# Start-up and pipeline reordering in a mixture-conditioned FFN kernel: shorter attention split, chunk split across Vector and Pool, earlier x_lo, finer projection interleave

A Trainium2 kernel in raw Bass, reviewed for correctness before it was run.

## The reference

~~~python
import numpy as np
import jax
import jax.numpy as jnp
def _softmax(x, axis=-1):
    return jax.nn.softmax(x, axis=axis)
def _gelu(x):
    return jax.nn.gelu(x, approximate=True)
def _silu(x):
    return jax.nn.silu(x)
def _sigmoid(x):
    return jax.nn.sigmoid(x)
def _layernorm(x, axis=-1, eps=1e-05):
    m = jnp.mean(x, axis=axis, keepdims=True)
    v = jnp.var(x, axis=axis, keepdims=True)
    return (x - m) / jnp.sqrt(v + eps)
def _scatter_add(tgt, idx, src, axis=0):
    return tgt.at[idx].add(src)
def _segment_sum(src, seg, n):
    return jax.ops.segment_sum(src, seg, n)
kernel_name = 'mk_adaln_ffn_d1_seqx_r8_f8005f'
def setup_inputs(seed: int=0):
    np.random.seed(seed)
    _w = jnp.asarray
    def _rec_inputs():
        import jax
        import jax.numpy as jnp
        _rk = jax.random.key(seed)
        x = -0.000125 + 0.9999 * jax.random.normal(jax.random.fold_in(_rk, 1), (128, 32, 512), jnp.float32)
        _lenS = 32 - jax.random.randint(jax.random.fold_in(_rk, 7), (128,), 0, max(1, 32 // 4) + 1, jnp.int32)
        _lenS2 = 32 - jax.random.randint(jax.random.fold_in(_rk, 8), (128,), 0, max(1, 32 // 4) + 1, jnp.int32)
        cond_128 = 0.0061147 + 1.02565 * jax.random.normal(jax.random.fold_in(_rk, 11), (128, 128), jnp.float32)
        return (x, cond_128)
    x, cond_128 = _rec_inputs()
    def _L0_cond_setup():
        import jax, jax.numpy as jnp
        import numpy as np
        K = 8
        T = 1.0
        D_EMBD = 128
        IN_C = 32
        OUT_C = 32
        BS = 32
        H = 512
        HID = 128
        key = jax.random.key(seed)
        ks = jax.random.split(key, 10)
        s = lambda fan_in: 1.0 / np.sqrt(fan_in)
        return {'x': jax.random.normal(ks[0], (BS, IN_C, H), dtype=jnp.float32), 'embedding': jax.random.normal(ks[1], (BS, D_EMBD), dtype=jnp.float32), 'W0': jax.random.normal(ks[2], (D_EMBD, HID), dtype=jnp.float32) * s(D_EMBD), 'b0': jnp.zeros((HID,), dtype=jnp.float32), 'W1': jax.random.normal(ks[3], (HID, HID), dtype=jnp.float32) * s(HID), 'b1': jnp.zeros((HID,), dtype=jnp.float32), 'W2': jax.random.normal(ks[4], (HID, K), dtype=jnp.float32) * s(HID), 'b2': jnp.zeros((K,), dtype=jnp.float32), 'weight': jax.random.normal(ks[5], (K, OUT_C, IN_C, 1), dtype=jnp.float32) * s(IN_C), 'bias_k': jax.random.normal(ks[6], (K, OUT_C), dtype=jnp.float32) * 0.1}
    _L0_cond_all = _L0_cond_setup()
    _L0_cond_in = {k: v for k, v in _L0_cond_all.items() if k in ('W0', 'b0', 'W1', 'b1', 'W2', 'b2', 'weight', 'bias_k')}
    del _L0_cond_all
    def _L0_ffn_setup():
        import jax, jax.numpy as jnp
        import numpy as np
        def sparsemax(z):
            E = z.shape[-1]
            z_sorted = -jnp.sort(-z, axis=-1)
            z_cum = jnp.cumsum(z_sorted, axis=-1)
            k = jnp.arange(1, E + 1, dtype=z.dtype)
            support = 1.0 + k * z_sorted > z_cum
            k_z = jnp.sum(support, axis=-1, keepdims=True)
            tau_sum = jnp.take_along_axis(z_cum, k_z.astype(jnp.int32) - 1, axis=-1)
            tau = (tau_sum - 1.0) / k_z.astype(z.dtype)
            return jnp.maximum(z - tau, 0.0)
        key = jax.random.key(seed)
        ks = jax.random.split(key, 6)
        B, S, D_IN, D_OUT, E, R = (8, 256, 512, 512, 8, 16)
        x = jax.random.normal(ks[0], (B, S, D_IN), dtype=jnp.float32)
        W_base = jax.random.normal(ks[1], (D_OUT, D_IN), dtype=jnp.float32) * D_IN ** (-0.5)
        b_base = jax.random.normal(ks[2], (D_OUT,), dtype=jnp.float32) * 0.01
        W_router = jax.random.normal(ks[3], (E, D_IN), dtype=jnp.float32) * D_IN ** (-0.5)
        b_router = jnp.zeros((E,), dtype=jnp.float32)
        lora_A = jax.random.normal(ks[4], (E, D_IN, R), dtype=jnp.float32) * D_IN ** (-0.5)
        lora_B = jnp.zeros((E, R, D_OUT), dtype=jnp.float32)
        return {'x': x, 'W_base': W_base, 'b_base': b_base, 'W_router': W_router, 'b_router': b_router, 'lora_A': lora_A, 'lora_B': lora_B}
    _L0_ffn_all = _L0_ffn_setup()
    _L0_ffn_in = {k: v for k, v in _L0_ffn_all.items() if k in ('W_base', 'b_base', 'W_router', 'b_router', 'lora_A', 'lora_B')}
    del _L0_ffn_all
    return {'x': x, 'cond_128': cond_128, 'L0_cond_W0': _L0_cond_in['W0'], 'L0_cond_b0': _L0_cond_in['b0'], 'L0_cond_W1': _L0_cond_in['W1'], 'L0_cond_b1': _L0_cond_in['b1'], 'L0_cond_W2': _L0_cond_in['W2'], 'L0_cond_b2': _L0_cond_in['b2'], 'L0_cond_weight': _L0_cond_in['weight'], 'L0_cond_bias_k': _L0_cond_in['bias_k'], 'L0_ffn_W_base': _L0_ffn_in['W_base'], 'L0_ffn_b_base': _L0_ffn_in['b_base'], 'L0_ffn_W_router': _L0_ffn_in['W_router'], 'L0_ffn_b_router': _L0_ffn_in['b_router'], 'L0_ffn_lora_A': _L0_ffn_in['lora_A'], 'L0_ffn_lora_B': _L0_ffn_in['lora_B']}
def reference(x, cond_128, L0_cond_W0, L0_cond_b0, L0_cond_W1, L0_cond_b1, L0_cond_W2, L0_cond_b2, L0_cond_weight, L0_cond_bias_k, L0_ffn_W_base, L0_ffn_b_base, L0_ffn_W_router, L0_ffn_b_router, L0_ffn_lora_A, L0_ffn_lora_B):
    import jax
    import jax.numpy as jnp
    def _L0_cond_ref(x, embedding, W0, b0, W1, b1, W2, b2, weight, bias_k):
        import jax, jax.numpy as jnp
        import numpy as np
        K = 8
        T = 1.0
        D_EMBD = 128
        IN_C = 32
        OUT_C = 32
        BS = 32
        H = 512
        HID = 128
        h = jax.nn.gelu(embedding @ W0 + b0, approximate=False)
        h = jax.nn.gelu(h @ W1 + b1, approximate=False)
        att = jax.nn.softmax((h @ W2 + b2) / T, axis=-1)
        agg_w = jnp.einsum('bk,koi->boi', att, weight[..., 0])
        agg_b = att @ bias_k
        out = jnp.einsum('boi,bih->boh', agg_w, x) + agg_b[:, :, None]
        return out
    def _L0_ffn_ref(x, W_base, b_base, W_router, b_router, lora_A, lora_B):
        import jax, jax.numpy as jnp
        import numpy as np
        def sparsemax(z):
            E = z.shape[-1]
            z_sorted = -jnp.sort(-z, axis=-1)
            z_cum = jnp.cumsum(z_sorted, axis=-1)
            k = jnp.arange(1, E + 1, dtype=z.dtype)
            support = 1.0 + k * z_sorted > z_cum
            k_z = jnp.sum(support, axis=-1, keepdims=True)
            tau_sum = jnp.take_along_axis(z_cum, k_z.astype(jnp.int32) - 1, axis=-1)
            tau = (tau_sum - 1.0) / k_z.astype(z.dtype)
            return jnp.maximum(z - tau, 0.0)
        base_out = jnp.einsum('bsd,od->bso', x, W_base) + b_base
        logits = jnp.einsum('bsd,ed->bse', x, W_router) + b_router
        weights = sparsemax(logits)
        h = jnp.einsum('bsd,edr->bser', x, lora_A)
        expert_out = jnp.einsum('bser,bse,ero->bso', h, weights, lora_B)
        return base_out + expert_out
    x = x + _L0_ffn_ref(_L0_cond_ref(x, cond_128, L0_cond_W0, L0_cond_b0, L0_cond_W1, L0_cond_b1, L0_cond_W2, L0_cond_b2, L0_cond_weight, L0_cond_bias_k), L0_ffn_W_base, L0_ffn_b_base, L0_ffn_W_router, L0_ffn_b_router, L0_ffn_lora_A, L0_ffn_lora_B)
    return x
_drawn_inputs = setup_inputs
def setup_inputs(seed=0):
    import zlib
    import numpy as np
    out = dict(_drawn_inputs(seed))
    spreads = {'L0_cond_b0': (0.0, 0.562),
     'L0_cond_b1': (0.0, 0.318),
     'L0_cond_b2': (0.0, 0.302),
     'L0_ffn_b_router': (0.0, 0.655),
     'L0_ffn_lora_B': (0.0, 0.1)}
    factors = {'L0_ffn_b_base': 6.151}
    for name, (base, spread) in spreads.items():
        noise = np.random.default_rng([zlib.crc32(name.encode()), seed]).standard_normal(out[name].shape)
        drawn = base * np.exp(spread * noise) if base else spread * noise
        out[name] = jnp.asarray(drawn.astype(out[name].dtype))
    for name, factor in factors.items():
        out[name] = (out[name] * factor).astype(out[name].dtype)
    return out
~~~

## The kernel before

This version passed the check below.

~~~python
from contextlib import ExitStack
import concourse.bass as bass
from concourse import mybir
F32 = mybir.dt.float32
F32R = mybir.dt.float32r
ALU = mybir.AluOpType
ACT = mybir.ActivationFunctionType
AX_X = mybir.AxisListType.X
P = 128
CH = 32
SPT = P // CH
def adaln_ffn_program(nc: bass.Bass, x, cond, wk, proj, b_row, lora_b, consts, out):
    TOK, D = x.shape
    TILES = TOK // P
    C = D // P
    B = TOK // CH
    K = wk.shape[0] // 4
    HALF = proj.shape[1] // C // 2
    E = 8
    ER = lora_b.shape[0]
    R = ER // E
    BH, HH, EH = D // 2, ER // 2, E // 2
    assert HALF == BH + HH + EH and ER == P
    OG = P // CH
    NG = CH // OG
    EARLY = 8
    FIRST, LAST = 2, TILES - 2
    AHEAD = 8
    ctx = ExitStack()
    with ctx:
        def sb(name, shape, dt=F32):
            return ctx.enter_context(nc.sbuf_tensor(name, shape, dt))
        def sem(name):
            return ctx.enter_context(nc.semaphore(name))
        xs = sb("xs", [P, TILES, D])
        x_hi = sb("x_hi", [P, 2, D], F32R)
        x_lo = sb("x_lo", [P, 2, D], F32R)
        agg = sb("agg", [P, TILES, 2, CH], F32R)
        agg_f = sb("agg_f", [P, TILES, CH])
        mixm = sb("mixm", [P, 2, 2, SPT, CH], F32R)
        y_hi = sb("y_hi", [P, 2, C, P], F32R)
        y_lo = sb("y_lo", [P, 2, C, P], F32R)
        y_tmp = sb("y_tmp", [P, C, P])
        proj_raw = sb("proj_raw", [P, C, 2, HALF])
        proj_hi = sb("proj_hi", [P, C, 2, HALF], F32R)
        proj_lo = sb("proj_lo", [P, C, 2, HALF], F32R)
        lb_raw = sb("lb_raw", [P, D])
        lb_hi = sb("lb_hi", [P, D], F32R)
        lb_lo = sb("lb_lo", [P, D], F32R)
        csum = sb("csum", [P, 2, HALF])
        ones_r = sb("ones_r", [P, P], F32R)
        ones8 = sb("ones8", [P, E])
        b_base = sb("b_base", [P, D])
        ab_row = sb("ab_row", [P, 2, D])
        warm = sb("warm", [P, 1])
        cond_sb = sb("cond_sb", [P, cond.shape[1]])
        const_sb = sb("const_sb", [P, consts.shape[1]])
        wk_raw = sb("wk_raw", [4 * K, wk.shape[1]])
        wk_hi = sb("wk_hi", [4 * K, wk.shape[1]], F32R)
        wk_st = sb("wk_st", [4 * K, wk.shape[1]], F32R)
        h0 = sb("h0", [P, B])
        h1 = sb("h1", [P, B])
        lg = sb("lg", [B, K])
        nmx = sb("nmx", [B, 1])
        ex = sb("ex", [B, K])
        esum = sb("esum", [B, 1])
        rsum = sb("rsum", [B, 1])
        att = sb("att", [B, K])
        att_hi = sb("att_hi", [B, K], F32R)
        att_st = sb("att_st", [B, 4, K])
        attT = sb("attT", [4 * K, B], F32R)
        abias = sb("abias", [P, TILES, 1])
        zb = sb("zb", [P, TILES, E])
        z = sb("z", [P, 2, E])
        zs = sb("zs", [P, 2, E])
        cs = sb("cs", [P, 2, E])
        tk = sb("tk", [P, 2, E])
        tau = sb("tau", [P, 2])
        wgt = sb("wgt", [P, 2, E])
        hb = sb("hb", [P, 2, ER])
        g = sb("g", [P, 2, ER])
        gT_hi = sb("gT_hi", [P, 2, P], F32R)
        gT_lo = sb("gT_lo", [P, 2, P], F32R)
        at = 0
        def columns(n, tile):
            nonlocal at
            at += n
            return tile[:, at - n:at]
        embT, w0, w1, w2, b2, b_router, b0, b1 = (columns(n, cond_sb) for n in (B, P, P, K, K, E, 1, 1))
        at = 0
        ident, inv_k, neg_lo = (columns(n, const_sb) for n in (P, E, 1))
        psA = ctx.enter_context(nc.psum_tensor("psA", [P, 4, 512], F32))
        psB = ctx.enter_context(nc.psum_tensor("psB", [P, 4, 512], F32))
        ps_y = psA[:, 0:2, :].rearrange("p b (c m n) -> p (b c) m n", c=C // 2, m=2)
        def ps_gT(p):
            return psA[:, 2 + p, 0:P]
        def ps_out(p):
            return psB[:, 2 * p:2 * p + 2, :]
        ps_h0, ps_h1, ps_lg = psA[:, 2, 0:B], psA[:, 3, 0:B], psA[:, 2, 128:128 + K]
        ps_attT, ps_abias = psA[0:4 * K, 3, 128:128 + B], psA[:, 2, 256:256 + B]
        ps_csum = psB[:, 0:2, 0:HALF]
        ps_agg = psB[:, 2:4, :].rearrange("p c (g b) -> p (c g) b", b=B)
        cond_in, wk_in, b_row_in, const_in, lb_in = (sem(n) for n in ("cond_in", "wk_in", "b_row_in", "const_in", "lb_in"))
        proj_in = [sem(f"proj_in{c}") for c in range(C)]
        warm_set, exp_loaded = sem("warm_set"), sem("exp_loaded")
        x_in = [sem("x_in_even"), sem("x_in_odd")]
        stored = sem("stored")
        ones_set = sem("ones_set")
        h0_mm, h0_done, h1_mm, h1_done, lg_mm = (sem(n) for n in ("h0_mm", "h0_done", "h1_mm", "h1_done", "lg_mm"))
        soft, exp_done, att_stacked = sem("soft"), sem("exp_done"), sem("att_stacked")
        att_mm, attT_done, abias_mm, abias_done = (sem(n) for n in ("att_mm", "attT_done", "abias_mm", "abias_done"))
        wk_hi_done, wk_st_done = sem("wk_hi_done"), sem("wk_st_done")
        mixm_zeroed, agg_f_act, agg_f_dve = sem("mixm_zeroed"), sem("agg_f_act"), sem("agg_f_dve")
        proj_hi_done, csum_mm, csum_done = (sem(n) for n in ("proj_hi_done", "csum_mm", "csum_done"))
        proj_lo_done = [sem(f"proj_lo_done{c}") for c in range(C)]
        lb_hi_done, lb_lo_done = sem("lb_hi_done"), sem("lb_lo_done")
        zb_part, zb_done = sem("zb_part"), sem("zb_done")
        agg_mm, agg_hi_done, agg_lo_done = sem("agg_mm"), sem("agg_hi_done"), sem("agg_lo_done")
        x_hi_done, x_lo_done, xb_done, xab_done = (sem(n) for n in ("x_hi_done", "x_lo_done", "xb_done", "xab_done"))
        mixm_done, ab_row_done, y_tmp_done = sem("mixm_done"), sem("ab_row_done"), sem("y_tmp_done")
        y_mm, y_hi_done, y_lo_done = sem("y_mm"), sem("y_hi_done"), sem("y_lo_done")
        proj_mm, g_done, gT_mm, gT_hi_done, gT_lo_done = (sem(n) for n in ("proj_mm", "g_done", "gT_mm", "gT_hi_done", "gT_lo_done"))
        out_mm, out_done = sem("out_mm"), sem("out_done")
        z_done, zs_done, cs_done, tk_done, tau_done, wgt_done, hb_done = (sem(n) for n in ("z_done", "zs_done", "cs_done", "tk_done", "tau_done", "wgt_done", "hb_done"))
        x_t = x.rearrange("(t p) d -> t p d", p=P)
        out_t = out.rearrange("(t p) d -> t p d", p=P)
        def landed(t, p):
            return (t - p) * 8 + 16
        block = ctx.enter_context(nc.Block())
        @block.sync
        def _(sp):
            def load(t, p, first=False):
                if not first:
                    sp.wait_ge(x_in[p], landed(t, p) - 16)
                sp.dma_start(xs[:, t, :], x_t[t]).then_inc(x_in[p], 16)
            def store(t):
                sp.wait_ge(out_done, t + 1)
                sp.dma_start(out_t[t], xs[:, t, :]).then_inc(stored, 16)
            sp.dma_start(cond_sb[:, :], cond).then_inc(cond_in, 16)
            sp.dma_start(wk_raw[:, :], wk).then_inc(wk_in, 16)
            sp.dma_start(const_sb[:, :], consts).then_inc(const_in, 16)
            load(0, 0, first=True)
            for c in range(C):
                sp.dma_start(proj_raw[:, c, :, :], proj[:, c * 2 * HALF:(c + 1) * 2 * HALF]
                             .rearrange("p (h n) -> p h n", h=2)).then_inc(proj_in[c], 16)
            load(1, 1, first=True)
            sp.dma_start(lb_raw[:, :], lora_b).then_inc(lb_in, 16)
            sp.dma_start(b_base[:, :], b_row.broadcast_to([P, D])).then_inc(b_row_in, 16)
            with sp.Fori(2, AHEAD - 1, 2) as t:
                load(t, 0)
                load(t + 1, 1)
            with sp.Fori(0, TILES - AHEAD - 1, 2) as t:
                load(t + AHEAD, 0)
                load(t + AHEAD + 1, 1)
                store(t)
                store(t + 1)
            with sp.Fori(TILES - AHEAD, TILES) as t:
                store(t)
            sp.wait_ge(stored, 16 * TILES)
        @block.gpsimd
        def _(pool):
            nc.gpsimd.memset(warm[:, :], 0.0).then_inc(warm_set, 1)
            nc.gpsimd.memset(ones_r[:, :].bitcast(F32), 1.0).then_inc(ones_set, 1)
            nc.gpsimd.memset(ones8[:, :], 1.0).then_inc(ones_set, 1)
            nc.gpsimd.memset(mixm[:, :, :, :, :].bitcast(F32), 0.0).then_inc(mixm_zeroed, 1)
            def lo_x(t, p):
                nc.gpsimd.tensor_tensor(x_lo[:, p, :], xs[:, t, :], x_hi[:, p, :].bitcast(F32),
                                        ALU.subtract).then_inc(x_lo_done, 1)
            def residual(t, p):
                nc.gpsimd.tensor_tensor(xs[:, t, :], xs[:, t, :], ab_row[:, p, :], ALU.add).then_inc(xb_done, 1)
                pool.wait_ge(b_row_in, 16)
                pool.wait_ge(xb_done, t + 1)
                nc.gpsimd.tensor_tensor(xs[:, t, :], xs[:, t, :], b_base[:, :], ALU.add).then_inc(xab_done, 1)
            def split_and_add(t, p):
                pool.wait_ge(x_hi_done, t + 1)
                pool.wait_ge(y_mm, t - 1)
                pool.wait_ge(ab_row_done, t + 1)
                lo_x(t, p)
                residual(t, p)
            pool.wait_ge(x_hi_done, 1)
            lo_x(0, 0)
            pool.wait_ge(proj_hi_done, C)
            nc.gpsimd.tensor_tensor(proj_lo[:, C - 1, :, :], proj_raw[:, C - 1, :, :],
                                    proj_hi[:, C - 1, :, :].bitcast(F32), ALU.subtract).then_inc(proj_lo_done[C - 1], 1)
            pool.wait_ge(x_hi_done, 2)
            lo_x(1, 1)
            pool.wait_ge(lb_hi_done, 1)
            nc.gpsimd.tensor_tensor(lb_lo[:, :], lb_raw[:, :], lb_hi[:, :].bitcast(F32), ALU.subtract).then_inc(lb_lo_done, 1)
            pool.wait_ge(ab_row_done, 1)
            residual(0, 0)
            pool.wait_ge(ab_row_done, 2)
            residual(1, 1)
            with pool.Fori(2, TILES - 1, 2) as t:
                split_and_add(t, 0)
                split_and_add(t + 1, 1)
        @block.scalar
        def _(act):
            def hi_x(t, p, first=False):
                act.wait_ge(x_in[p], landed(t, p))
                if not first:
                    act.wait_ge(y_mm, t - 1)
                nc.scalar.copy(x_hi[:, p, :], xs[:, t, :]).then_inc(x_hi_done, 1)
            def hi_y(t, p):
                act.wait_ge(y_mm, t + 1)
                nc.scalar.copy(y_hi[:, p, :, :], ps_y[:, :, 0, :]).then_inc(y_hi_done, 1)
            def spread_mix(t, p, first=False):
                if not first:
                    act.wait_ge(y_mm, t - 1)
                for s in range(SPT):
                    q = slice(CH * s, CH * s + CH)
                    cp = nc.scalar.copy(mixm[q, p, :, s, :], agg[q, t, :, :].bitcast(F32))
                cp.then_inc(mixm_done, 1)
            def scale_csum(t, p, first=False):
                if not first:
                    act.wait_ge(xab_done, t - 1)
                nc.scalar.activation(ab_row[:, p, :].rearrange("p (h n) -> p h n", h=2), csum[:, :, 0:BH],
                                     ACT.Copy, scale=abias[:, t, :]).then_inc(ab_row_done, 1)
            def hi_gT(t, p):
                act.wait_ge(gT_mm, t + 1)
                nc.scalar.copy(gT_hi[:, p, :], ps_gT(p)).then_inc(gT_hi_done, 1)
            act.wait_ge(warm_set, 1)
            nc.scalar.activation(warm[:, :], warm[:, :], ACT.Gelu).then_inc(exp_loaded, 1)
            act.wait_ge(cond_in, 16)
            act.wait_ge(h0_mm, 1)
            nc.scalar.activation(h0[:, :], ps_h0, ACT.Gelu, bias=b0).then_inc(h0_done, 1)
            act.wait_ge(h1_mm, 1)
            nc.scalar.activation(h1[:, :], ps_h1, ACT.Gelu, bias=b1).then_inc(h1_done, 1)
            act.wait_ge(exp_loaded, 1)
            nc.scalar.activation(warm[:, :], warm[:, :], ACT.Exp).then_inc(exp_loaded, 1)
            act.wait_ge(soft, 2)
            nc.scalar.activation(ex[:, :], lg[:, :], ACT.Exp, bias=nmx[:, :],
                                 accum_out=esum[:, :]).then_inc(exp_done, 1)
            hi_x(0, 0, first=True)
            def lay_out_agg(tiles):
                for j in range(OG // 2):
                    for s in range(SPT):
                        cp = nc.scalar.copy(agg_f[CH * s:CH * s + CH, tiles, :].rearrange("p t (g j) -> p j t g", j=OG)[:, j],
                                            ps_agg[CH * j:CH * j + CH].rearrange("p g (t s) -> p s t g", s=SPT)[:, s, tiles])
                cp.then_inc(agg_f_act, 1)
            def hi_agg(tiles, n):
                act.wait_ge(agg_f_act, n)
                act.wait_ge(agg_f_dve, n)
                nc.scalar.copy(agg[:, tiles, 0, :], agg_f[:, tiles, :]).then_inc(agg_hi_done, 1)
            act.wait_ge(agg_mm, 1)
            lay_out_agg(slice(0, EARLY))
            hi_agg(slice(0, EARLY), 1)
            act.wait_ge(mixm_zeroed, 1)
            act.wait_ge(agg_lo_done, 1)
            spread_mix(0, 0, first=True)
            spread_mix(1, 1, first=True)
            for c in range(C):
                act.wait_ge(proj_in[c], 16)
                nc.scalar.copy(proj_hi[:, c, :, :], proj_raw[:, c, :, :]).then_inc(proj_hi_done, 1)
            hi_x(1, 1, first=True)
            lay_out_agg(slice(EARLY, TILES))
            hi_agg(slice(EARLY, TILES), 2)
            act.wait_ge(lb_in, 16)
            nc.scalar.copy(lb_hi[:, :], lb_raw[:, :]).then_inc(lb_hi_done, 1)
            hi_y(0, 0)
            hi_y(1, 1)
            act.wait_ge(csum_done, 1)
            act.wait_ge(abias_done, SPT)
            scale_csum(0, 0, first=True)
            scale_csum(1, 1, first=True)
            hi_x(2, 0)
            scale_csum(2, 0)
            hi_x(3, 1)
            scale_csum(3, 1)
            spread_mix(2, 0)
            spread_mix(3, 1)
            act.wait_ge(agg_lo_done, 2)
            def step(t, p, y_more=True, x_more=True):
                if y_more:
                    hi_y(t + 2, p)
                if x_more:
                    hi_x(t + 4, p)
                    scale_csum(t + 4, p)
                hi_gT(t, p)
                if x_more:
                    spread_mix(t + 4, p)
            with act.Fori(0, TILES - 5, 2) as t:
                step(t, 0)
                step(t + 1, 1)
            step(TILES - 4, 0, x_more=False)
            step(TILES - 3, 1, x_more=False)
            step(TILES - 2, 0, y_more=False, x_more=False)
            step(TILES - 1, 1, y_more=False, x_more=False)
        @block.vector
        def _(dve):
            dve.wait_ge(wk_in, 16)
            nc.vector.tensor_copy(wk_hi[:, :], wk_raw[:, :]).then_inc(wk_hi_done, 1)
            dve.wait_ge(wk_hi_done, 1)
            dve.wait_ge(const_in, 16)
            nc.vector.scalar_tensor_tensor(wk_st[:, :], wk_hi[:, :].bitcast(F32), neg_lo[0:4 * K], wk_raw[:, :],
                                           ALU.mult, ALU.add).then_inc(wk_st_done, 1)
            dve.wait_ge(lg_mm, 1)
            nc.vector.tensor_tensor(lg[:, :], ps_lg, b2, ALU.add).then_inc(soft, 1)
            dve.wait_ge(soft, 1)
            nc.vector.tensor_reduce(nmx[:, :], lg[:, :], AX_X, ALU.max, negate=True).then_inc(soft, 1)
            dve.wait_ge(exp_done, 1)
            nc.vector.reciprocal(rsum[:, :], esum[:, :]).then_inc(soft, 1)
            dve.wait_ge(soft, 3)
            nc.vector.tensor_scalar(att[:, :], ex[:, :], rsum[:, :], None, ALU.mult).then_inc(soft, 1)
            dve.wait_ge(soft, 4)
            nc.vector.tensor_copy(att_hi[:, :], att[:, :]).then_inc(soft, 1)
            dve.wait_ge(soft, 5)
            nc.vector.tensor_copy(att_st[:, 0:2, :], att_hi[:, :].bitcast(F32).unsqueeze(1).broadcast_to([B, 2, K])
                                  ).then_inc(att_stacked, 1)
            nc.vector.tensor_tensor(att_st[:, 2:4, :], att[:, :].unsqueeze(1).broadcast_to([B, 2, K]),
                                    att_hi[:, :].bitcast(F32).unsqueeze(1).broadcast_to([B, 2, K]),
                                    ALU.subtract).then_inc(att_stacked, 1)
            dve.wait_ge(att_mm, 1)
            nc.vector.tensor_copy(attT[:, :], ps_attT).then_inc(attT_done, 1)
            def lay_out_agg(tiles):
                for j in range(OG // 2, OG):
                    for s in range(SPT):
                        cp = nc.vector.tensor_copy(agg_f[CH * s:CH * s + CH, tiles, :].rearrange("p t (g j) -> p j t g", j=OG)[:, j],
                                                   ps_agg[CH * j:CH * j + CH].rearrange("p g (t s) -> p s t g", s=SPT)[:, s, tiles])
                cp.then_inc(agg_f_dve, 1)
            def lo_agg(tiles, n):
                dve.wait_ge(agg_hi_done, n)
                nc.vector.tensor_tensor(agg[:, tiles, 1, :], agg_f[:, tiles, :], agg[:, tiles, 0, :].bitcast(F32),
                                        ALU.subtract).then_inc(agg_lo_done, 1)
            dve.wait_ge(agg_mm, 1)
            lay_out_agg(slice(0, EARLY))
            lo_agg(slice(0, EARLY), 1)
            dve.wait_ge(abias_mm, 1)
            for s in range(SPT):
                q = slice(CH * s, CH * s + CH)
                nc.vector.tensor_copy(abias[q, :, 0], ps_abias[q].rearrange("p (t s) -> p s t", s=SPT)[:, s]).then_inc(abias_done, 1)
            for c in range(C - 1):
                dve.wait_ge(proj_hi_done, c + 1)
                nc.vector.tensor_tensor(proj_lo[:, c, :, :], proj_raw[:, c, :, :], proj_hi[:, c, :, :].bitcast(F32),
                                        ALU.subtract).then_inc(proj_lo_done[c], 1)
            def lo_y(t, p, part):
                if part == 0:
                    dve.wait_ge(y_hi_done, t + 1)
                    nc.vector.tensor_tensor(y_tmp[:, :, :], ps_y[:, :, 0, :], y_hi[:, p, :, :].bitcast(F32),
                                            ALU.subtract).then_inc(y_tmp_done, 1)
                else:
                    dve.wait_ge(y_tmp_done, t + 1)
                    nc.vector.tensor_tensor(y_lo[:, p, :, :], ps_y[:, :, 1, :], y_tmp[:, :, :], ALU.add).then_inc(y_lo_done, 1)
            lay_out_agg(slice(EARLY, TILES))
            lo_y(0, 0, 0)
            lo_y(0, 0, 1)
            dve.wait_ge(csum_mm, 1)
            nc.vector.tensor_copy(csum[:, :, :], ps_csum).then_inc(csum_done, 1)
            lo_agg(slice(EARLY, TILES), 2)
            lo_y(1, 1, 0)
            lo_y(1, 1, 1)
            dve.wait_ge(abias_done, SPT)
            dve.wait_ge(csum_done, 1)
            for h in range(2):
                zh = zb[:, :, EH * h:EH * h + EH]
                nc.vector.tensor_tensor(zh, abias[:, :, :].broadcast_to([P, TILES, EH]),
                                        csum[:, h, BH + HH:HALF].unsqueeze(1).broadcast_to([P, TILES, EH]),
                                        ALU.mult).then_inc(zb_part, 1)
            dve.wait_ge(zb_part, 2)
            nc.vector.tensor_tensor(zb[:, :, :], zb[:, :, :], b_router.unsqueeze(1).broadcast_to([P, TILES, E]),
                                    ALU.add).then_inc(zb_done, 1)
            dve.wait_ge(zb_done, 1)
            dve.wait_ge(ones_set, 2)
            def route(t, p):
                ps = ps_out(p)
                dve.wait_ge(proj_mm, t + 1)
                nc.vector.tensor_tensor(z[:, p, :].rearrange("p (h e) -> p h e", h=2), ps[:, :, BH + HH:HALF],
                                        zb[:, t, :].rearrange("p (h e) -> p h e", h=2), ALU.add).then_inc(z_done, 1)
                dve.wait_ge(z_done, t + 1)
                nc.vector.scalar_tensor_tensor(hb[:, p, :].rearrange("p (h n) -> p h n", h=2), csum[:, :, BH:BH + HH],
                                               abias[:, t, :], ps[:, :, BH:BH + HH],
                                               ALU.mult, ALU.add).then_inc(hb_done, 1)
                nc.vector.max(zs[:, p, :], z[:, p, :]).then_inc(zs_done, 1)
                dve.wait_ge(zs_done, t + 1)
                nc.vector.tensor_tensor_scan(cs[:, p, :], ones8[:, :], zs[:, p, :], -1.0, ALU.mult, ALU.add).then_inc(cs_done, 1)
                dve.wait_ge(cs_done, t + 1)
                nc.vector.tensor_tensor(tk[:, p, :], cs[:, p, :], inv_k, ALU.mult).then_inc(tk_done, 1)
                dve.wait_ge(tk_done, t + 1)
                nc.vector.tensor_reduce(tau[:, p:p + 1], tk[:, p, :], AX_X, ALU.max).then_inc(tau_done, 1)
                dve.wait_ge(tau_done, t + 1)
                nc.vector.tensor_scalar(wgt[:, p, :], z[:, p, :], tau[:, p:p + 1], 0.0,
                                        ALU.subtract, ALU.max).then_inc(wgt_done, 1)
                dve.wait_ge(hb_done, t + 1)
                dve.wait_ge(wgt_done, t + 1)
                nc.vector.tensor_tensor(g[:, p, :].rearrange("p (e r) -> p e r", e=E),
                                        hb[:, p, :].rearrange("p (e r) -> p e r", e=E),
                                        wgt[:, p, :].unsqueeze(2).broadcast_to([P, E, R]), ALU.mult).then_inc(g_done, 1)
            def lo_gT(t, p):
                dve.wait_ge(gT_hi_done, t + 1)
                nc.vector.tensor_tensor(gT_lo[:, p, :], ps_gT(p), gT_hi[:, p, :].bitcast(F32),
                                        ALU.subtract).then_inc(gT_lo_done, 1)
            def finish(t, p):
                dve.wait_ge(xab_done, t + 1)
                dve.wait_ge(out_mm, t + 1)
                nc.vector.tensor_tensor(xs[:, t, :].rearrange("p (h n) -> p h n", h=2), ps_out(p)[:, :, 0:BH],
                                        xs[:, t, :].rearrange("p (h n) -> p h n", h=2), ALU.add).then_inc(out_done, 1)
            def step(t, p, y_more=True):
                route(t, p)
                if y_more:
                    lo_y(t + 2, p, 0)
                lo_gT(t, p)
                if y_more:
                    lo_y(t + 2, p, 1)
                finish(t, p)
            with dve.Fori(0, LAST - 1, 2) as t:
                step(t, 0)
                step(t + 1, 1)
            step(LAST, 0, y_more=False)
            step(LAST + 1, 1, y_more=False)
        @block.tensor
        def _(pe):
            pe.wait_ge(cond_in, 16)
            nc.tensor.matmul(ps_h0, w0, embT, start=True, stop=True).then_inc(h0_mm, 1)
            pe.wait_ge(h0_done, 1)
            nc.tensor.matmul(ps_h1, w1, h0[:, :], start=True, stop=True).then_inc(h1_mm, 1)
            pe.wait_ge(h1_done, 1)
            nc.tensor.matmul(ps_lg, h1[:, :], w2, start=True, stop=True).then_inc(lg_mm, 1)
            pe.wait_ge(att_stacked, 2)
            pe.wait_ge(const_in, 16)
            nc.tensor.transpose(ps_attT, att_st[:, :, :].rearrange("b c k -> b (c k)"), ident).then_inc(att_mm, 1)
            pe.wait_ge(attT_done, 1)
            pe.wait_ge(wk_st_done, 1)
            for n in range(NG):
                mm = nc.tensor.matmul(ps_agg[:, n, :], wk_st[:, n * P:(n + 1) * P], attT[:, :], start=True, stop=True)
            mm.then_inc(agg_mm, 1)
            nc.tensor.matmul(ps_abias, wk_st[:, NG * P:], attT[:, :], start=True, stop=True).then_inc(abias_mm, 1)
            def mix(t, p, before=True):
                if before:
                    pe.wait_ge(y_lo_done, t)
                pe.wait_ge(mixm_done, t + 1)
                pe.wait_ge(x_lo_done, t + 1)
                mh = mixm[:, p, :, :, :].rearrange("p h s o -> p (h s o)")
                for c in range(C):
                    xh, xl = x_hi[:, p, c * P:(c + 1) * P], x_lo[:, p, c * P:(c + 1) * P]
                    nc.tensor.matmul(ps_y[:, c, :, :].rearrange("p m n -> p (m n)"), xh, mh, start=True, stop=True)
                    mm = nc.tensor.matmul(ps_y[:, c, 1, :], xl, mh[:, 0:P], start=False, stop=True, skip_group_check=True)
                mm.then_inc(y_mm, 1)
            def project(p, chunks):
                for c in chunks:
                    for n, (a, b) in enumerate(((y_hi, proj_hi), (y_hi, proj_lo), (y_lo, proj_hi))):
                        for h in range(2):
                            mm = nc.tensor.matmul(ps_out(p)[:, h, 0:HALF], a[:, p, c, :], b[:, c, h, :],
                                                  start=(c == 0 and n == 0), stop=(c == C - 1 and n == 2))
                return mm
            def transpose_g(t, p):
                pe.wait_ge(g_done, t + 1)
                nc.tensor.transpose(ps_gT(p), g[:, p, :], ident).then_inc(gT_mm, 1)
            def lora_out(t, p):
                pe.wait_ge(gT_lo_done, t + 1)
                for n, (a, b) in enumerate(((gT_hi, lb_hi), (gT_hi, lb_lo), (gT_lo, lb_hi))):
                    for h in range(2):
                        mm = nc.tensor.matmul(ps_out(p)[:, h, 0:BH], a[:, p, :], b[:, h * BH:(h + 1) * BH],
                                              start=False, stop=(n == 2), skip_group_check=True)
                mm.then_inc(out_mm, 1)
            def step(t, p, before=True, more=True):
                pe.wait_ge(y_lo_done, t + 1)
                if before == "far":
                    pe.wait_ge(out_done, t - 1)
                project(p, range(0, 2))
                if before:
                    transpose_g(t - 1, 1 - p)
                project(p, range(2, 3))
                if before:
                    lora_out(t - 1, 1 - p)
                project(p, range(3, C)).then_inc(proj_mm, 1)
                if more:
                    mix(t + 2, p)
            mix(0, 0, before=False)
            pe.wait_ge(ones_set, 2)
            for c in range(C):
                pe.wait_ge(proj_lo_done[c], 1)
                for part in (proj_hi, proj_lo):
                    for h in range(2):
                        mm = nc.tensor.matmul(ps_csum[:, h, :], ones_r[:, :], part[:, c, h, :],
                                              start=(c == 0 and part is proj_hi), stop=(c == C - 1 and part is proj_lo))
            mm.then_inc(csum_mm, 1)
            mix(1, 1)
            pe.wait_ge(csum_done, 1)
            pe.wait_ge(agg_f_act, 2)
            pe.wait_ge(agg_f_dve, 2)
            pe.wait_ge(lb_lo_done, 1)
            step(0, 0, before=False)
            step(1, 1)
            with pe.Fori(FIRST, LAST - 1, 2) as t:
                step(t, 0, before="far")
                step(t + 1, 1, before="far")
            step(LAST, 0, before="far", more=False)
            step(LAST + 1, 1, before="far", more=False)
            transpose_g(LAST + 1, 1)
            lora_out(LAST + 1, 1)
def kernel(x, cond_128, L0_cond_W0, L0_cond_b0, L0_cond_W1, L0_cond_b1, L0_cond_W2, L0_cond_b2, L0_cond_weight,
           L0_cond_bias_k, L0_ffn_W_base, L0_ffn_b_base, L0_ffn_W_router, L0_ffn_b_router, L0_ffn_lora_A,
           L0_ffn_lora_B):
    import numpy as np
    import concourse.bacc as bacc
    from concourse.bass_utils import run_bass_kernel_spmd
    x = np.asarray(x)
    S, ch, D = x.shape
    E, _, R = L0_ffn_lora_A.shape
    K = L0_cond_W2.shape[1]
    wbT = np.asarray(L0_ffn_W_base).T.reshape(D, 2, D // 2)
    la = np.asarray(L0_ffn_lora_A).transpose(1, 0, 2).reshape(D, 2, E * R // 2)
    wrT = np.asarray(L0_ffn_W_router).T.reshape(D, 2, E // 2)
    proj = np.concatenate([wbT, la, wrT], axis=2).reshape(D // 128, 128, -1).transpose(1, 0, 2).reshape(128, -1)
    def rows(v):
        return np.repeat(np.asarray(v)[None], 128, axis=0)
    cond = np.concatenate([np.asarray(cond_128).T, np.asarray(L0_cond_W0), np.asarray(L0_cond_W1),
                           np.asarray(L0_cond_W2), rows(L0_cond_b2), rows(L0_ffn_b_router),
                           np.asarray(L0_cond_b0)[:, None], np.asarray(L0_cond_b1)[:, None]], axis=1)
    wk = np.concatenate([np.asarray(L0_cond_weight).reshape(K, -1)] + [np.asarray(L0_cond_bias_k)] * (128 // ch), axis=1)
    wk = np.concatenate([wk] * 4, axis=0)
    b_row = np.asarray(L0_ffn_b_base)[None]
    lora_b = np.asarray(L0_ffn_lora_B).reshape(E * R, D)
    consts = np.zeros((128, 128 + E + 1), np.float32)
    consts[:, :128] = np.eye(128, dtype=np.float32)
    consts[:, 128:128 + E] = np.float32(1.0) / np.arange(1, E + 1, dtype=np.float32)
    for c in (1, 3):
        consts[c * K:(c + 1) * K, 128 + E] = -1.0
    arrays = {"x_in_dram": x.reshape(S * ch, D), "cond_dram": cond, "wk_dram": wk, "proj_dram": proj,
              "b_row_dram": b_row, "lora_b_dram": lora_b, "consts_dram": consts}
    arrays = {n: np.ascontiguousarray(a) for n, a in arrays.items()}
    nc = bacc.Bacc("TRN2", target_bir_lowering=False, num_devices=1)
    args = [nc.dram_tensor(n, a.shape, mybir.dt.from_np(a.dtype), kind="ExternalInput").ap() for n, a in arrays.items()]
    args.append(nc.dram_tensor("out_dram", (S * ch, D), F32, kind="ExternalOutput").ap())
    adaln_ffn_program(nc, *args)
    r = run_bass_kernel_spmd(nc, [arrays], core_ids=[0])
    return r.results[0]["out_dram"].reshape(S, ch, D)
~~~

## The change

The change shortens the serial start and takes stalls out of the per-tile pipeline. The attention weights are split into high and low float32r parts straight from `ex` and `rsum`, and the rounding of the projection weights moves ahead of the mixing-matrix layout, with the low parts shared evenly between Vector and Pool. Pool now prepares `x_lo` two tiles ahead of the residual it adds, and Scalar issues `scale_csum` two tiles ahead instead of four. On TensorE the transpose of `g` comes after ten of the 24 projection matmuls, and in the last step the LoRA product of the previous tile moves behind the projection.

~~~diff
--- before.py
+++ after.py
@@ -22,8 +22,9 @@
     BH, HH, EH = D // 2, ER // 2, E // 2
     assert HALF == BH + HH + EH and ER == P
     OG = P // CH
     NG = CH // OG
+    CD = 2
     EARLY = 8
     FIRST, LAST = 2, TILES - 2
     AHEAD = 8
     ctx = ExitStack()
@@ -64,11 +65,9 @@
         nmx = sb("nmx", [B, 1])
         ex = sb("ex", [B, K])
         esum = sb("esum", [B, 1])
         rsum = sb("rsum", [B, 1])
-        att = sb("att", [B, K])
-        att_hi = sb("att_hi", [B, K], F32R)
-        att_st = sb("att_st", [B, 4, K])
+        att_st = sb("att_st", [B, 4, K], F32R)
         attT = sb("attT", [4 * K, B], F32R)
         abias = sb("abias", [P, TILES, 1])
         zb = sb("zb", [P, TILES, E])
         z = sb("z", [P, 2, E])
@@ -171,29 +170,29 @@
                 pool.wait_ge(b_row_in, 16)
                 pool.wait_ge(xb_done, t + 1)
                 nc.gpsimd.tensor_tensor(xs[:, t, :], xs[:, t, :], b_base[:, :], ALU.add).then_inc(xab_done, 1)
             def split_and_add(t, p):
-                pool.wait_ge(x_hi_done, t + 1)
-                pool.wait_ge(y_mm, t - 1)
+                pool.wait_ge(x_hi_done, t + 3)
+                pool.wait_ge(y_mm, t + 1)
                 pool.wait_ge(ab_row_done, t + 1)
-                lo_x(t, p)
+                lo_x(t + 2, p)
                 residual(t, p)
             pool.wait_ge(x_hi_done, 1)
             lo_x(0, 0)
-            pool.wait_ge(proj_hi_done, C)
-            nc.gpsimd.tensor_tensor(proj_lo[:, C - 1, :, :], proj_raw[:, C - 1, :, :],
-                                    proj_hi[:, C - 1, :, :].bitcast(F32), ALU.subtract).then_inc(proj_lo_done[C - 1], 1)
+            for c in range(CD, C):
+                pool.wait_ge(proj_hi_done, c + 1)
+                nc.gpsimd.tensor_tensor(proj_lo[:, c, :, :], proj_raw[:, c, :, :],
+                                        proj_hi[:, c, :, :].bitcast(F32), ALU.subtract).then_inc(proj_lo_done[c], 1)
             pool.wait_ge(x_hi_done, 2)
             lo_x(1, 1)
             pool.wait_ge(lb_hi_done, 1)
             nc.gpsimd.tensor_tensor(lb_lo[:, :], lb_raw[:, :], lb_hi[:, :].bitcast(F32), ALU.subtract).then_inc(lb_lo_done, 1)
-            pool.wait_ge(ab_row_done, 1)
-            residual(0, 0)
-            pool.wait_ge(ab_row_done, 2)
-            residual(1, 1)
-            with pool.Fori(2, TILES - 1, 2) as t:
+            with pool.Fori(0, TILES - 3, 2) as t:
                 split_and_add(t, 0)
                 split_and_add(t + 1, 1)
+            for t in (TILES - 2, TILES - 1):
+                pool.wait_ge(ab_row_done, t + 1)
+                residual(t, t % 2)
         @block.scalar
         def _(act):
             def hi_x(t, p, first=False):
                 act.wait_ge(x_in[p], landed(t, p))
@@ -230,8 +229,12 @@
             act.wait_ge(soft, 2)
             nc.scalar.activation(ex[:, :], lg[:, :], ACT.Exp, bias=nmx[:, :],
                                  accum_out=esum[:, :]).then_inc(exp_done, 1)
             hi_x(0, 0, first=True)
+            for c in range(C):
+                act.wait_ge(proj_in[c], 16)
+                nc.scalar.copy(proj_hi[:, c, :, :], proj_raw[:, c, :, :]).then_inc(proj_hi_done, 1)
+            hi_x(1, 1, first=True)
             def lay_out_agg(tiles):
                 for j in range(OG // 2):
                     for s in range(SPT):
                         cp = nc.scalar.copy(agg_f[CH * s:CH * s + CH, tiles, :].rearrange("p t (g j) -> p j t g", j=OG)[:, j],
@@ -247,36 +250,31 @@
             act.wait_ge(mixm_zeroed, 1)
             act.wait_ge(agg_lo_done, 1)
             spread_mix(0, 0, first=True)
             spread_mix(1, 1, first=True)
-            for c in range(C):
-                act.wait_ge(proj_in[c], 16)
-                nc.scalar.copy(proj_hi[:, c, :, :], proj_raw[:, c, :, :]).then_inc(proj_hi_done, 1)
-            hi_x(1, 1, first=True)
+            hi_y(0, 0)
             lay_out_agg(slice(EARLY, TILES))
             hi_agg(slice(EARLY, TILES), 2)
+            hi_x(2, 0)
+            spread_mix(2, 0)
             act.wait_ge(lb_in, 16)
             nc.scalar.copy(lb_hi[:, :], lb_raw[:, :]).then_inc(lb_hi_done, 1)
-            hi_y(0, 0)
             hi_y(1, 1)
             act.wait_ge(csum_done, 1)
             act.wait_ge(abias_done, SPT)
             scale_csum(0, 0, first=True)
             scale_csum(1, 1, first=True)
-            hi_x(2, 0)
-            scale_csum(2, 0)
             hi_x(3, 1)
-            scale_csum(3, 1)
-            spread_mix(2, 0)
             spread_mix(3, 1)
             act.wait_ge(agg_lo_done, 2)
             def step(t, p, y_more=True, x_more=True):
                 if y_more:
                     hi_y(t + 2, p)
                 if x_more:
                     hi_x(t + 4, p)
-                    scale_csum(t + 4, p)
                 hi_gT(t, p)
+                if y_more:
+                    scale_csum(t + 2, p)
                 if x_more:
                     spread_mix(t + 4, p)
             with act.Fori(0, TILES - 5, 2) as t:
                 step(t, 0)
@@ -299,17 +297,12 @@
             nc.vector.tensor_reduce(nmx[:, :], lg[:, :], AX_X, ALU.max, negate=True).then_inc(soft, 1)
             dve.wait_ge(exp_done, 1)
             nc.vector.reciprocal(rsum[:, :], esum[:, :]).then_inc(soft, 1)
             dve.wait_ge(soft, 3)
-            nc.vector.tensor_scalar(att[:, :], ex[:, :], rsum[:, :], None, ALU.mult).then_inc(soft, 1)
-            dve.wait_ge(soft, 4)
-            nc.vector.tensor_copy(att_hi[:, :], att[:, :]).then_inc(soft, 1)
-            dve.wait_ge(soft, 5)
-            nc.vector.tensor_copy(att_st[:, 0:2, :], att_hi[:, :].bitcast(F32).unsqueeze(1).broadcast_to([B, 2, K])
-                                  ).then_inc(att_stacked, 1)
-            nc.vector.tensor_tensor(att_st[:, 2:4, :], att[:, :].unsqueeze(1).broadcast_to([B, 2, K]),
-                                    att_hi[:, :].bitcast(F32).unsqueeze(1).broadcast_to([B, 2, K]),
-                                    ALU.subtract).then_inc(att_stacked, 1)
+            ex2, hi2, lo2 = ex[:, :].unsqueeze(1).broadcast_to([B, 2, K]), att_st[:, 0:2, :], att_st[:, 2:4, :]
+            nc.vector.tensor_scalar(hi2, ex2, rsum[:, :], None, ALU.mult).then_inc(att_stacked, 1)
+            dve.wait_ge(att_stacked, 1)
+            nc.vector.scalar_tensor_tensor(lo2, ex2, rsum[:, :], hi2.bitcast(F32), ALU.mult, ALU.subtract).then_inc(att_stacked, 1)
             dve.wait_ge(att_mm, 1)
             nc.vector.tensor_copy(attT[:, :], ps_attT).then_inc(attT_done, 1)
             def lay_out_agg(tiles):
                 for j in range(OG // 2, OG):
@@ -320,19 +313,19 @@
             def lo_agg(tiles, n):
                 dve.wait_ge(agg_hi_done, n)
                 nc.vector.tensor_tensor(agg[:, tiles, 1, :], agg_f[:, tiles, :], agg[:, tiles, 0, :].bitcast(F32),
                                         ALU.subtract).then_inc(agg_lo_done, 1)
+            for c in range(CD):
+                dve.wait_ge(proj_hi_done, c + 1)
+                nc.vector.tensor_tensor(proj_lo[:, c, :, :], proj_raw[:, c, :, :], proj_hi[:, c, :, :].bitcast(F32),
+                                        ALU.subtract).then_inc(proj_lo_done[c], 1)
             dve.wait_ge(agg_mm, 1)
             lay_out_agg(slice(0, EARLY))
             lo_agg(slice(0, EARLY), 1)
             dve.wait_ge(abias_mm, 1)
             for s in range(SPT):
                 q = slice(CH * s, CH * s + CH)
                 nc.vector.tensor_copy(abias[q, :, 0], ps_abias[q].rearrange("p (t s) -> p s t", s=SPT)[:, s]).then_inc(abias_done, 1)
-            for c in range(C - 1):
-                dve.wait_ge(proj_hi_done, c + 1)
-                nc.vector.tensor_tensor(proj_lo[:, c, :, :], proj_raw[:, c, :, :], proj_hi[:, c, :, :].bitcast(F32),
-                                        ALU.subtract).then_inc(proj_lo_done[c], 1)
             def lo_y(t, p, part):
                 if part == 0:
                     dve.wait_ge(y_hi_done, t + 1)
                     nc.vector.tensor_tensor(y_tmp[:, :, :], ps_y[:, :, 0, :], y_hi[:, p, :, :].bitcast(F32),
@@ -415,9 +408,9 @@
             pe.wait_ge(h1_done, 1)
             nc.tensor.matmul(ps_lg, h1[:, :], w2, start=True, stop=True).then_inc(lg_mm, 1)
             pe.wait_ge(att_stacked, 2)
             pe.wait_ge(const_in, 16)
-            nc.tensor.transpose(ps_attT, att_st[:, :, :].rearrange("b c k -> b (c k)"), ident).then_inc(att_mm, 1)
+            nc.tensor.transpose(ps_attT, att_st[:, :, :].rearrange("b c k -> b (c k)").bitcast(F32), ident).then_inc(att_mm, 1)
             pe.wait_ge(attT_done, 1)
             pe.wait_ge(wk_st_done, 1)
             for n in range(NG):
                 mm = nc.tensor.matmul(ps_agg[:, n, :], wk_st[:, n * P:(n + 1) * P], attT[:, :], start=True, stop=True)
@@ -433,14 +426,14 @@
                     xh, xl = x_hi[:, p, c * P:(c + 1) * P], x_lo[:, p, c * P:(c + 1) * P]
                     nc.tensor.matmul(ps_y[:, c, :, :].rearrange("p m n -> p (m n)"), xh, mh, start=True, stop=True)
                     mm = nc.tensor.matmul(ps_y[:, c, 1, :], xl, mh[:, 0:P], start=False, stop=True, skip_group_check=True)
                 mm.then_inc(y_mm, 1)
-            def project(p, chunks):
-                for c in chunks:
-                    for n, (a, b) in enumerate(((y_hi, proj_hi), (y_hi, proj_lo), (y_lo, proj_hi))):
-                        for h in range(2):
-                            mm = nc.tensor.matmul(ps_out(p)[:, h, 0:HALF], a[:, p, c, :], b[:, c, h, :],
-                                                  start=(c == 0 and n == 0), stop=(c == C - 1 and n == 2))
+            def project(p, first, last):
+                for m in range(first, last):
+                    c, n, h = m // 6, m % 6 // 2, m % 2
+                    a, b = ((y_hi, proj_hi), (y_hi, proj_lo), (y_lo, proj_hi))[n]
+                    mm = nc.tensor.matmul(ps_out(p)[:, h, 0:HALF], a[:, p, c, :], b[:, c, h, :],
+                                          start=(m < 2), stop=(m >= 6 * C - 2))
                 return mm
             def transpose_g(t, p):
                 pe.wait_ge(g_done, t + 1)
                 nc.tensor.transpose(ps_gT(p), g[:, p, :], ident).then_inc(gT_mm, 1)
@@ -454,15 +447,15 @@
             def step(t, p, before=True, more=True):
                 pe.wait_ge(y_lo_done, t + 1)
                 if before == "far":
                     pe.wait_ge(out_done, t - 1)
-                project(p, range(0, 2))
+                project(p, 0, 10)
                 if before:
                     transpose_g(t - 1, 1 - p)
-                project(p, range(2, 3))
-                if before:
+                project(p, 10, 18)
+                if before and more is not None:
                     lora_out(t - 1, 1 - p)
-                project(p, range(3, C)).then_inc(proj_mm, 1)
+                project(p, 18, 6 * C).then_inc(proj_mm, 1)
                 if more:
                     mix(t + 2, p)
             mix(0, 0, before=False)
             pe.wait_ge(ones_set, 2)
@@ -483,9 +476,10 @@
             with pe.Fori(FIRST, LAST - 1, 2) as t:
                 step(t, 0, before="far")
                 step(t + 1, 1, before="far")
             step(LAST, 0, before="far", more=False)
-            step(LAST + 1, 1, before="far", more=False)
+            step(LAST + 1, 1, before="far", more=None)
+            lora_out(LAST, 0)
             transpose_g(LAST + 1, 1)
             lora_out(LAST + 1, 1)
 def kernel(x, cond_128, L0_cond_W0, L0_cond_b0, L0_cond_W1, L0_cond_b1, L0_cond_W2, L0_cond_b2, L0_cond_weight,
            L0_cond_bias_k, L0_ffn_W_base, L0_ffn_b_base, L0_ffn_W_router, L0_ffn_b_router, L0_ffn_lora_A,
~~~

## The check

The check is the build for the chip, then a run in the instruction-level simulator with its race detector on. The run must end, and the outputs must be finite and agree with the reference within bounds. The ways it can end:

A. it passes
B. a data race: two accesses to the same memory (SBUF, PSUM or DRAM) that nothing orders, a PSUM bank conflict among them
C. a semaphore race: a wait that different increments can meet, or an increment or clear that is not ordered with a wait and can change what the wait sees
D. deadlock or hang: instructions wait on each other for ever, whether the build finds the cycle, the simulator stops, or the run times out
E. NaN or inf turns up in an output or on the way
F. wrong values: finite, but they differ from the reference by more than the check allows
G. a read of memory that was never written or still holds another tile's data, or an access out of bounds
H. the build refuses the kernel: no space, an operand or instruction that the hardware rules do not allow, or a check of the builder such as low-precision accumulation
I. the chip stops the program with an error

## The review, before the run

Sizes: TILES = 32, C = 4, K = 8, HALF = 324, LAST = 30.

**Pool lookahead (the riskiest change).** `split_and_add(t)` now does `lo_x(t + 2, p)` and then `residual(t, p)`.
- `Fori(0, TILES - 3, 2)` gives t = 0..28, so `lo_x` covers tiles 2..31 and `residual` covers 0..29. The Python tail adds 30 and 31. `lo_x` 0 and 1 come before the loop.
- `x_lo[p]` is free because `pool.wait_ge(y_mm, t + 1)` means mix(t) has finished. `x_hi` is ready through `x_hi_done >= t + 3`, whose largest value, 32, equals the total.
- `residual(t)` overwrites `xs[t]` after `lo_x(t)`, covered by `ab_row_done >= t + 1`, since `scale_csum(t)` stands behind `hi_y(t)` and so behind mix(t), which waited for `x_lo_done >= t + 1`, and after `hi_x(t)`, covered by `x_hi_done >= t + 1` two steps before. The tail has no `x_hi_done` wait, but steps 28 and 29 already waited for 31 and 32.
- `hi_x(t+4)` cannot overwrite `x_hi[p]` early. It needs `y_mm >= t + 3`, hence mix(t+2), hence `x_lo_done >= t + 3`.

**`ab_row`.** `scale_csum` runs for 0 and 1 before the loop, then for t+2 with t = 0..29, so 32 increments in tile order. Each waits `xab_done >= t - 1` for its own tile, so the two-slot reuse is ordered.

**Deadlock in steady state.**
- mix(t+2) needs `x_lo` of t+2, which also needs `ab_row_done >= t + 1`.
- That is `scale_csum(t)` in Scalar's step t-2, behind `hi_gT(t-2)`.
- Its transpose is in TensorE's step t-1, before mix(t+2).
- `scale_csum(t)` also needs `xab_done >= t - 1`, from Pool's step t-2. No cycle.
- For t = 0 and 1, `scale_csum(0)` and `scale_csum(1)` wait for `csum_done`, `abias_done` and mix(1). mix(1) needs `lo_x(1)`, issued before Pool's loop.

**Start-up order.**
- Scalar's `hi_y(0, 0)` waits for mix(0), which needs `mixm_done` 1 and `x_lo_done` 1, both issued earlier.
- Vector's two `proj_lo` chunks wait only for `proj_hi`, now ahead of Scalar's `agg_mm` wait.
- Pool handles chunks 2 and 3; each `proj_lo_done[c]` gets one increment.
- `spread_mix(2, 0)` and `spread_mix(3, 1)` read tiles below EARLY = 8, covered by `agg_lo_done` 1. Later tiles follow the wait for 2.

**Attention split.**
- `soft` now ends at 3, and the remaining waits ask for 1, 2 and 3.
- `hi2` raises `att_stacked` to 1 and Vector waits for it before `lo2`; TensorE waits for 2.
- `lo2` is `ex * rsum - hi`, the earlier arithmetic. Its extra float32r rounding already happened in the copy to `attT`.
- The transpose sees F32 on both operands and on the output through `.bitcast(F32)`. No use of `att` or `att_hi` remains.

**TensorE.**
- In `project`, m // 6, m % 6 // 2 and m % 2 reproduce the old order. `start` holds for m = 0, 1 and `stop` for 22, 23, one per bank.
- The pieces 0..10, 10..18, 18..24 cover all 24 matmuls.
- The earlier transpose still follows the previous step's `lora_out`, whose `gT_lo_done` wait frees the `ps_gT` bank.
- `more=None` skips `lora_out` only in step 31. `lora_out(LAST, 0)` follows, before `transpose_g(31)`, so `out_mm` stays in order.
- Vector's `finish(30)` waits for `out_mm` 31. Step 31 needs only `out_done` 30, `y_lo_done` 32 and `g_done` 31, so that closes.

**PSUM banks.**
- `lora_out(30)` writes psB banks 0 and 1; route(31) reads banks 2 and 3.
- `ps_csum` and `ps_agg` are in separate banks. Scalar and Vector read `ps_agg` in separate 32-partition quadrants, which the Trainium skill's PSUM page says do not collide.
- The `csum_done`, `agg_f_act` and `agg_f_dve` waits before `step(0, 0)` remain, so `ps_out` reuse is safe.

**Bounds.** The largest indices are 28 + 1 + 2 = 31 on Pool and 26 + 1 + 4 = 31 on Scalar.

Least trust goes to the Pool/Scalar coupling through `ab_row_done` ahead of `lo_x(t + 2, p)`; it traces clean.

A 90%, B 3%, C 1%, D 2%, E 0.5%, F 1%, G 0.5%, H 1.5%, I 0.5%.

Forecast: A

## The result

The version passed the check.

## Which parts matter

Each of these was run through the same check:

- the change without its part at lines 175 to 196 (from `pool.wait_ge(x_hi_done, t + 1)`) of the kernel before: deadlocked ("DeadlockException: Deadlock detected! / simulate(): machine quiescent with 27 timeline(s) still parked — deadlock: /   core 0 I-1033: parked on SemWait { wait: SyncWait { sync_type: semaphore, id: 162, ant_name: Some("out_done"), wait_mode: sem_ge_reg, wait_value: None, wait_reg: Some("SP_tmp_133") }, receive_overhead_ns: 0 }")
- the change without its part at lines 324 to 419 (from `dve.wait_ge(agg_mm, 1)`) of the kernel before: was refused by the build ("AssertionError: matmul: lhsT has dtype dt.float32r and rhs dt.float32; when either input is float32 or float32r both must have the same dtype (the compiler back end fails NEFF generation with NCC_IBIR034 "Mixing of 32-bit and non-32-bit Matmult inputs not supported"); tensor_copy one operand into a tile of the other's dtype /   line 518, in kernel: adaln_ffn_program(nc, *args) /   line 402, in adaln_ffn_program: @block.tensor")

## Why

The version passed. Two runs with a part left out bear on two places; for the other places, the orders below are read from the code.

**Dtype of the transpose.** `att_st` is now F32R and `ident` is F32. The line `att_st[:, :, :].rearrange("b c k -> b (c k)").bitcast(F32)` makes both operands F32. The run without lines 324 to 419 lost this bitcast while the F32R allocation stayed. The build refused it: "lhsT has dtype dt.float32r and rhs dt.float32". That run also restored Vector's old `proj_lo` loop, but the message names only the matmul dtypes.

**Pool part.** Leaving out lines 175 to 196 deadlocked. Two reasons can be read from the code, and the message does not separate them.

- Old Pool computes only chunk `C - 1`, which is 3, and new Vector only `range(CD)`, chunks 0 and 1. Nothing raises `proj_lo_done[2]`. On TensorE the csum loop stands before `mix(1, 1)`, so it stops at c = 2.
- Even with chunk 2 supplied, a cycle remains.
  - TensorE's `mix(2, 0)` is in `step(0, 0)` and waits for `x_lo_done` 3.
  - Old Pool's first loop trip, t = 2, puts `pool.wait_ge(ab_row_done, t + 1)`, that is 3, before `lo_x(2, 0)`.
  - Scalar's start-up now raises `ab_row_done` only to 2. The third increment is `scale_csum(2, 0)` in Scalar's step 0.
  - That stands after `hi_y(2, 0)`, which waits for `y_mm` 3, raised by the same `mix(2, 0)`.

The parked instruction shown waits on `out_done`, as the stores on the sync engine do. It is a consequence of either stall. A run with only one of the two reasons restored was not run.

**Why the new Pool order closes.** `split_and_add(t)` runs `lo_x(t + 2, p)` behind `ab_row_done >= t + 1`. For t = 0 and 1 the start-up calls of `scale_csum` supply this. For t from 2 on, `scale_csum(t)` is in Scalar's step t-2. It follows `hi_y(t)`, which needs mix(t) from TensorE's step t-2. It also follows `hi_gT(t-2)`, whose transpose is in TensorE's step t-1. Both precede mix(t+2), which is in step t.

**Buffer reuse.** `pool.wait_ge(y_mm, t + 1)` means mix(t) has read `x_lo[p]` before `lo_x(t + 2, p)` writes it. The wait for `x_hi_done >= t + 3` orders this too, because `hi_x(t + 2, p)` itself waits for `y_mm >= t + 1`; keeping the old `t - 1` was not run. `xs[t]` is changed only after `hi_x(t)` and `lo_x(t)` have read it.

**Tail counts.** The loop covers t = 0 to 29, so `lo_x` reaches 31 and `residual` reaches 29. The two calls after it bring `xab_done` to 32, which `finish` of tile 31 needs. Dropping them would leave `finish` of tile 30 waiting for 31; not run. `lora_out(LAST, 0)` stands before `lora_out(LAST + 1, 1)`, so `out_mm` counts in tile order and reaches 32.

**Projection.** The pieces 0 to 10, 10 to 18 and 18 to 24 give each of the 24 matmuls once. `start=(m < 2)` opens each of the two banks once.

**Attention numerics.** `lo2` subtracts the stored `hi2` from `ex * rsum`, after a wait for `att_stacked` 1. The outputs agreed with the reference.

**Not settled.** The Scalar reordering, the projection interleave, the moved LoRA product and the new attention arithmetic were not run separately. No timing is shown, so whether anything became faster is open.

## On a chip

The simulator pass does not show the speed on a chip, nor that the chip rounds float32r writes such as `att_st` as the simulator does; nothing shown settles either. The quadrant-wise sharing of `ps_agg` by Scalar and Vector rests on the PSUM page of the Trainium skill, which reports different quadrants of one bank as running clean.

## The review in hindsight

The forecast was right. The deciding step was the trace headed "Deadlock in steady state", with the later remark that the Pool/Scalar coupling deserves least trust. The run without the Pool part did deadlock, so that is where parts of the change depend on each other, although the missing `proj_lo_done[2]` increment explains that run as well. The review's line "each `proj_lo_done[c]` gets one increment" is the count that excludes this second reason.

The note that the transpose sees F32 "on both operands and on the output through `.bitcast(F32)`" also named a necessary line: without it the build refused the kernel.

Two small gaps are real. The steady-state trace follows `scale_csum(t)` only through `hi_gT(t-2)` and `xab_done`. It leaves out `hi_y(t)` and `hi_x(t + 2)`, which stand earlier in the same Scalar step and wait for mix(t). Those waits close in TensorE's step t-2, but they form a cycle when Pool keeps the old order. Also, "Each waits `xab_done >= t - 1` for its own tile" does not hold for tiles 0 and 1, which use `first=True`; they need no wait, because no earlier tile uses their slots. Neither gap changes the verdict.

## What to carry to other kernels

When one engine's work is issued later, list every wait that stands before its increment on that engine, and check that none depends on the instruction that will wait for it. When work is divided anew between engines, count the increments of each semaphore over both halves: here, taking back only Pool's half leaves `proj_lo_done[2]` with no increment, and taking back only Vector's half would have chunk 2 written by both engines. When a buffer changes from float32 to float32r, check every matmul and transpose that reads it, since the build refuses a float32r operand beside a float32 one.
